# A change to a kernel

A Trainium2 kernel in raw Bass. Each change is traced through the code before it is run; then its result is given, and at the end why.

## The inputs

From the reference program:

~~~python
kernel_name = 'mk_seq_postln_d4_jaxref_r8_6b11e8'
~~~

The reference program's inputs, by name, type and shape:

~~~text
L0_attn_x: float32 [4, 512, 128]
L0_attn_time_decay: float32 [128, 1]
L0_attn_time_first: float32 [128, 1]
L0_attn_time_mix: float32 [1, 1, 128]
L0_attn_Wk: float32 [128, 128]
L0_attn_Wv: float32 [128, 128]
L0_attn_Wr: float32 [128, 128]
L0_attn_Wo: float32 [128, 128]
L0_ffn_W: float32 [8, 128, 128]
L0_ffn_b: float32 [8, 128]
L0_ffn_logits: float32 [8]
L0_ffn_u: float32 [8]
L1_attn_Wq: float32 [8, 8]
L1_attn_Wk: float32 [8, 8]
L1_attn_Wv: float32 [8, 8]
L1_attn_W_out: float32 [128, 128]
L1_attn_b_out: float32 [128]
L1_ffn_gate_w: float32 [8, 128]
L1_ffn_gate_b: float32 [8]
L1_ffn_w1: float32 [8, 128, 176]
L1_ffn_b1: float32 [8, 176]
L1_ffn_w3: float32 [8, 128, 176]
L1_ffn_b3: float32 [8, 176]
L1_ffn_w2: float32 [8, 176, 128]
L1_ffn_b2: float32 [8, 128]
L1_ffn_sw1: float32 [128, 176]
L1_ffn_sb1: float32 [176]
L1_ffn_sw3: float32 [128, 176]
L1_ffn_sb3: float32 [176]
L1_ffn_sw2: float32 [176, 128]
L1_ffn_sb2: float32 [128]
L2_attn_wq: float32 [128, 128]
L2_attn_wk: float32 [128, 128]
L2_attn_wv: float32 [128, 128]
L2_attn_wo: float32 [128, 128]
L2_ffn_ln1_w: float32 [128]
L2_ffn_ln2_w: float32 [128]
L2_ffn_wqkv: float32 [192, 128]
L2_ffn_wo: float32 [128, 128]
L2_ffn_gate_w: float32 [8, 128]
L2_ffn_w13: float32 [8, 512, 128]
L2_ffn_w2: float32 [8, 128, 256]
L3_attn_Wq: float32 [128, 128]
L3_attn_bq: float32 [128]
L3_attn_Wk: float32 [128, 32]
L3_attn_bk: float32 [32]
L3_attn_Wv: float32 [128, 32]
L3_attn_bv: float32 [32]
L3_attn_Wo: float32 [128, 128]
L3_attn_bo: float32 [128]
L3_attn_slopes: float32 [16]
L3_ffn_ln1_g: float32 [128]
L3_ffn_ln1_b: float32 [128]
L3_ffn_w1: float32 [512, 128]
L3_ffn_b1: float32 [512]
L3_ffn_ln2_g: float32 [512]
L3_ffn_ln2_b: float32 [512]
L3_ffn_w2: float32 [128, 512]
L3_ffn_b2: float32 [128]
~~~

## The kernel

This version passes the check below. Parts that the changes do not touch are left out, as marked.

~~~python
from contextlib import ExitStack
import numpy as np
import concourse.bass as bass
from concourse import mybir
F32 = mybir.dt.float32
BF16 = mybir.dt.bfloat16
ALU = mybir.AluOpType
ACT = mybir.ActivationFunctionType
AX_X = mybir.AxisListType.X
AX_XY = mybir.AxisListType.XY
P = 128
NB = 4
T = 512
NT = T // P
H = 16
HD = P // H
GH = 4
NG = H // GH
PARTS = 3
STACK = HD * PARTS * PARTS
ALIBI = 2 * PARTS
ROWS_SHIFT = P - PARTS
VW = 32
E = 8
NGATE = 9
MASKED = -1.0e30
FLT_MAX = 3.0e38
LN_EPS = 1e-5
(L0_MIX, L0_LINEAR, L1_ATTN, L1_MOE, L2_ATTN, L2_GQA, L2_MOE, L3_ATTN, L3_FFN) = range(9)
LAST = L3_FFN
NORMS = {L0_MIX: ("ln",), L0_LINEAR: ("ln",), L1_ATTN: ("ln",), L1_MOE: ("ln",), L2_ATTN: ("ln", "rms"),
         L2_GQA: ("rms",), L2_MOE: ("ln",), L3_ATTN: ("ln", "ln"), L3_FFN: ("ln",)}
# ... lines 33 to 39 stand in the diff
    dict(phase=L2_ATTN, kv=H, scale=HD ** -0.5, causal=True, rope=0, alibi=False),
    dict(phase=L2_GQA, kv=NG, scale=HD ** -0.5, causal=True, rope=1, alibi=False),
    dict(phase=L3_ATTN, kv=NG, scale=1.0, causal=True, rope=None, alibi=True),
]
PREP_USES = [5 if c["rope"] is not None else 3 for c in LAYERS]
PREP_BASE = [sum(NB * n for n in PREP_USES[:i]) for i in range(4)]
CHAINS = [(0,), (1, 2), (3,)]
_WHOLE = [(t, [j]) for t in range(NT) for j in range(GH)]
_CAUSAL = [(t, [j]) for t in range(2) for j in range(GH)] + [(2, [0, 1]), (2, [2, 3]), (3, [0, 1, 2, 3])]
ST_ITEMS = [_CAUSAL if c["causal"] else _WHOLE for c in LAYERS]
S_ITEMS = [[(NT - 1 - t, js) for t, js in _CAUSAL] if c["causal"] else _WHOLE for c in LAYERS]
NI = [len(x) for x in S_ITEMS]
ITEM_BASE = [sum(NB * NG * n for n in NI[:i]) for i in range(4)]
S_ORDER = [[0, 1, 5] * 5 + [1] if n == 16 else ([0, 1, 5] * 4)[:n] for n in NI]
def s_back(L, i):
# ... lines 55 to 63 left out
    before = chain[at - 1] if at else None
    after = chain[at + 1] if at + 1 < len(chain) else None
    is_first, is_last = isinstance(b, int) and b == 0, isinstance(b, int) and b == NB - 1
    last_block = None if is_first and before is None else (before, NB - 1) if is_first else (L, b - 1)
    next_block = None if is_last and after is None else (after, 0) if is_last else (L, b + 1)
    prev = (L, b, g - 1) if g else last_block and (*last_block, NG - 1)
    follow = (L, b, g + 1) if g < NG - 1 else next_block and (*next_block, 0)
    ahead = (L, b, g + 2) if g < 2 else next_block and (*next_block, g - 2)
    return prev, follow, ahead, next_block if g == 0 else None, last_block
NORM_BESIDE, LINEAR_SUM_BESIDE, LINEAR_NORM_BESIDE = 0, 5, 7
XT_BESIDE, LINEAR_BESIDE, LINEAR_XT_BESIDE = 3, 4, 11
SHIFT_BESIDE = {0: 7, 1: 4, 3: 4}
AFTER = {L1_MOE: 1, L2_MOE: 3}
PE_START = {L1_MOE: {0: 0, 1: 1, 2: 2, 3: 3, 4: 4}, L2_MOE: {0: 0, 1: 1, 2: 2}}
DVE_START = {L1_MOE: {0: 0, 1: 1, 2: 2, 3: 3}, L2_MOE: {3: 2}}
ACT_START = {L1_MOE: {4: ["v"], 6: ["q0"], 7: ["q1"], 8: ["k0"], 9: ["k1"]}, L2_MOE: {1: ["q"], 2: ["k"], 6: ["q1"], 8: ["k1"]}}
PE_PREP = {True: {0: 0, 2: 1, 4: 2, 6: 3, 8: 4}, False: {0: 0, 2: 1, 4: 2}}
DVE_PREP = {True: {0: 0, 2: 1, 4: 2, 6: 3}, False: {5: 2}}
ACT_PREP = {True: {0: ["xts"], 4: ["q0"], 6: ["q1"], 8: ["v", "k0"], 9: ["k1"]},
# ... lines 83 to 94 stand in the diff
BEFORE = {L1_MOE: 0, L2_MOE: 2}
MOE_CHUNKS = {L1_MOE: 13, L2_MOE: 16}
MOE_BASE = {L1_MOE: 0, L2_MOE: NB * 13}
W_COLS, _at = {}, 0
for _n, _w in [("l0_k", P), ("l0_v", P), ("l0_r", P), ("l0_o", P), ("l1_out", P),
               ("l2_q", P), ("l2_qs", P), ("l2_k", P), ("l2_ks", P), ("l2_v", P), ("l2_o", P),
               ("g_q", P), ("g_qs", P), ("g_k", 32), ("g_ks", 32), ("g_v", 32), ("g_o", P),
               ("l3_q", P), ("l3_k", 32), ("l3_v", 32), ("l3_o", P), ("l1_gate", E), ("l2_gate", E)]:
    W_COLS[_n] = (_at, _at + _w)
    _at += _w
W_TOTAL = _at
C_COLS, _at = {}, 0
for _n, _w in [("decay", 1), ("first", 1), ("mix", 1), ("ln1_w", 1), ("ln2_w", 1), ("bq", 1), ("bk", 1),
               ("f_ln1_g", 1), ("f_ln1_b", 1), ("f_ln2_g", 4), ("f_ln2_b", 4), ("m_b1", 13), ("m_b3", 13)]:
# ... lines 109 to 137 left out
def end_at(L, b):
    return EARLIER if is_last(b) and any(L == c[-1] for c in CHAINS) else LATER
def at_least(eng, sem, count):
    if isinstance(count, int) and count <= 0:
        return
    eng.wait_ge(sem, count)
def build(nc, d):
    ctx = ExitStack()
    with ctx:
        def sb(name, shape, dt=F32):
            return ctx.enter_context(nc.sbuf_tensor(name, shape, dt))
        def sem(name):
            return ctx.enter_context(nc.semaphore(name))
# ... lines 151 to 179 left out
        QS = sb("QS", [P, H, T], BF16)
        KS = sb("KS", [P, H, T], BF16)
        PQ = sb("PQ", [P, PARTS, T], BF16)
        PK = sb("PK", [P, PARTS, T], BF16)
        QF = sb("QF", [P, T])
        KF = sb("KF", [P, T])
        RA = sb("RA", [P, 2, T])
        SA = sb("RB", [P, 2, T + 1])
        RB = SA[:, :, 0:T]
        W0 = RA[:, :, :].rearrange("p a (n d) -> p (a n) d", d=P)
        VST = sb("VST", [P, NT, P])
        VA = sb("VA", [P, NT, H, VW])
        PT = [sb(f"PT{i}", [P, GH, T]) for i in range(2)]
        M = [sb(f"M{i}", [P, NT * GH]) for i in range(2)]
        MR = sb("MR", [P, NT * GH])
        MS = [sb(f"MS{i}", [P, NT, PARTS, GH], BF16) for i in range(2)]
# ... lines 196 to 204 stand in the diff
        slope_p = sb("slope_p", [H, PARTS], BF16)
        slope_w = sb("slope_w", [H, PARTS, T], BF16)
        YB = sb("YB", [P, NT, P])
        N1 = sb("N1", [P, NT, P])
        N2 = sb("N2", [P, NT, P])
        ST = sb("ST", [P, NT, 6])
        MV = sb("MV", [P, NT, 2])
        MS2 = sb("MS2", [P, NT])
        VE = sb("VE", [P, NT])
        RSTD = sb("RSTD", [P, NT])
        neg_half = sb("neg_half", [P, NT])
        bqs = sb("bqs", [P, 1])
        GL = sb("GL", [P, NB * NT, E])
        GE = sb("GE", [P, NB * NT, E])
# ... lines 219 to 222 left out
        GW = sb("GW", [P, NB * NT, NGATE])
# ... lines 224 to 243 left out
        qt0 = S1[0]
        LD_1 = 16 * (4 + 3 * H + 4)
        ld_c, ld_w0 = sem("load_first"), sem("load_l0_weights")
        ld_x, ld_0, ld_w, ld_1, ld_m1, ld_m2, ld_f = (sem("load_" + n) for n in
                                                      ("x", "l0", "weights", "l1", "moe1", "moe2", "ffn"))
        pool_const = sem("pool_const")
        pool_passed, pe_passed, dve_passed, sp_passed = sem("pool_passed"), sem("pe_passed"), sem("dve_passed"), sem("sp_passed")
        y_ready, y_added, var_ready, rstd_ready, normed, x_saved, xt_ready, xt_evac, out_done = (sem(n) for n in (
            "pe_y", "dve_y_added", "dve_var", "pool_rstd", "dve_normed", "pool_x_saved", "pe_xt", "act_xt", "dma_out"))
        z_sem, z2_sem, sel_ready, xm0_ready, xm_ready, kvr_ready, km_ready, ke_ready, rwkv_ready = (sem(n) for n in (
            "act_z", "dve_z", "dve_sel", "pool_xm0", "dve_xm", "pe_kvr", "dve_km", "act_ke", "dve_rwkv"))
        c0a, c0b, sg_ready = sem("act_cols0"), sem("dve_cols0"), sem("act_sigmoid")
        kv_ready, wkv_ready, gated = sem("dve_kv"), sem("dve_wkv"), sem("pool_gated")
        (proj_ready, prep_evac, parts_ready, parts_stored, v_placed, s_ready, max_done, m_split, mt_ready, m_evac,
         st_ready, exp_done, pv_done, o_evac, xts_ready, alibi_rows) = (sem(n) for n in (
# ... lines 259 to 266 stand in the diff
        stack_landed = [sem(f"dma_stack{g}") for g in range(NG)]
        shift_landed = [sem(f"dma_shift{i}") for i in range(2)]
        (lg_ready, gm_ready, ge_ready, gw_ready, gt_ready, gt_evac, rwb_ready, ab_ready, a_evac, u_ready, s1_ready,
         h_ready, yc_done) = (sem(n) for n in (
             "pe_logits", "dve_gmax", "act_gexp", "dve_gates", "pe_gates_t", "act_gates_t", "pool_rwb", "pe_ab", "act_a", "dve_u",
             "act_silu", "dve_h", "pe_chunk"))
        gates_placed, summed = sem("pool_gates"), sem("dve_summed")
        (qs_ready, qm_ready, fu_ready, fb_ready, fg_ready, fv_ready, fr_ready, fn_ready, ft_ready, ft_evac) = (sem(n) for n in (
            "dve_absum", "pe_absum", "pe_up", "dve_up", "act_gelu", "dve_fvar", "pool_frstd", "dve_fnorm", "pe_ft", "act_ft"))
# ... lines 276 to 282 stand in the diff
            return CC[0:rows, C_COLS[name][0] + i:C_COLS[name][0] + i + 1]
        def rc(name):
            return RC[:, R_COLS[name][0]:R_COLS[name][1]]
        def blk(t, b):
            return t[:, b * T:(b + 1) * T] if isinstance(b, int) else t[:, bass.ds(b * T, T)]
        def tiles(ap, n=NT):
            return ap.rearrange("p (a b) -> p a b", a=n)
        Y = bank[6]
        block = ctx.enter_context(nc.Block())
        NEXT_BIAS = {L0_MIX: lambda: BSEL[:, :], L0_LINEAR: lambda: rc("b_out"), L2_MOE: lambda: rc("bo"),
                     L3_ATTN: lambda: rc("f_b2")}
        def attn_weights(L):
            return [(WQKV1[:, 0, :], None, WQKV1[:, 1, :], None, WQKV1[:, 2, :], wc("l1_out")),
                    (wc("l2_q"), wc("l2_qs"), wc("l2_k"), wc("l2_ks"), wc("l2_v"), wc("l2_o")),
                    (wc("g_q"), wc("g_qs"), wc("g_k"), wc("g_ks"), wc("g_v"), wc("g_o")),
# ... lines 298 to 304 left out
        def item(L, b, g, i=0):
# ... lines 306 to 314 left out
        def xt_bank(p, b):
            here = p in (L1_ATTN, L2_ATTN, L2_GQA, L3_ATTN) and not (is_last(b) and p != L2_ATTN)
            return bank[6] if here else bank[7]
# ... lines 318 to 338 left out
        def _(sp):
# ... lines 340 to 354 left out
            for i, n in enumerate(("l1_wq", "l1_wk", "l1_wv")):
                for h in range(H):
                    sp.dma_start(WQKV1[h * HD:(h + 1) * HD, i, h * HD:(h + 1) * HD], d[n]).then_inc(ld_1, 16)
# ... lines 358 to 368 left out
            def store_parts(L, b):
                B = b + NB * L
                nk = LAYERS[L]["kv"] * HD
                for g in range(NG):
                    at_least(sp, stack_landed[g], B * 32)
                at_least(sp, parts_ready, B * 2 + 1)
                for j in range(PARTS):
                    sp.dma_start(bass.AP(tensor=scr_q, offset=j * T, ap=[[9 * T, P], [3 * T, 3], [1, T]]),
                                 PQ[:, :, :]).then_inc(parts_stored, 16)
                at_least(sp, parts_ready, B * 2 + 2)
                for i in range(PARTS):
                    sp.dma_start(bass.AP(tensor=scr_k, offset=3 * i * T, ap=[[9 * T, nk], [T, 3], [1, T]]),
                                 PK[0:nk, :, :]).then_inc(parts_stored, 16)
                at_least(sp, parts_stored, (B + 1) * 96)
            def load_stack(L, b, g):
# ... lines 384 to 388 left out
                sp.dma_start(QS[0:STACK, g * GH:(g + 1) * GH, :],
                             bass.AP(tensor=scr_q, offset=g * GH * STACK * T, ap=[[T, STACK], [STACK * T, GH], [1, T]])
                             ).then_inc(stack_landed[g], 16)
                n = GH if LAYERS[L]["kv"] == H else 1
                sp.dma_start(KS[0:STACK, g * n:(g + 1) * n, :],
                             bass.AP(tensor=scr_k, offset=g * n * STACK * T, ap=[[T, STACK], [STACK * T, n], [1, T]])
# ... lines 395 to 399 left out
                                 MSB[g % 2][i * GH:(i + 1) * GH, :]).then_inc(shift_landed[g % 2], 16)
            def passed(b):
                if not isinstance(b, int):
                    sp.sem_inc(sp_passed, 1)
            def store_o(L, b, g):
                sp.wait_ge(o_evac, U(L, b, g) + 1)
                passed(b)
                if g == 0:
                    at_least(sp, o_landed, (b + NB * L) * 32)
                    passed(b)
                sp.dma_start(bass.AP(tensor=scr_o, offset=g * P * T, ap=[[T, P], [1, T]]), OT[:, :]).then_inc(o_stored, 16)
            def load_o(L, b):
                B = b + NB * L
                sp.wait_ge(o_stored, (U(L, b, NG - 1) + 1) * 16)
# ... lines 414 to 432 stand in the diff
                    sp.wait_ge(st_ready, ITEM_BASE[L])
                    for i in range(PARTS):
                        for k in range(2):
                            r = STACK + 2 * i + k
                            sp.dma_start(QS[r:r + 1, :, :], slope_w[:, i, :]).then_inc(alibi_rows, 16)
                    sp.dma_start(KS[STACK:STACK + ALIBI, 0:NG, :], d["kpos"]).then_inc(alibi_rows, 16)
                if starts_chain(L):
                    store_parts(L, 0)
                    for g in range(3):
                        load_stack(L, 0, g)
                    load_shift(L, 0, 0)
                def unit(L, b, g):
                    prev, follow, ahead, prep, end = neighbours(L, b, g)
                    if g == 0:
                        load_stack(L, b, 3)
                    if g >= 2 and ahead:
                        load_stack(ahead[0], ahead[1], g - 1)
                    if prev:
                        store_o(*prev)
                    if follow:
                        load_shift(*follow)
                    if end and g == 0:
                        load_o(*end)
# ... lines 456 to 470 stand in the diff
            sp.dma_start(MW1[:, :], d["m2_w1"]).then_inc(ld_m2, 16)
            sp.dma_start(MW3[:, :], d["m2_w3"]).then_inc(ld_m2, 16)
            sp.dma_start(MW2[:, :, :], d["m2_w2"]).then_inc(ld_m2, 16)
            attention_sp(2)
            attention_sp(3)
            with sp.Fori(0, NB) as b:
                sp.wait_ge(normed, b + 4 * LAST + 1)
                sp.dma_start(d["out"][bass.ds(b, 1)].rearrange("a (t p) c -> p (a t) c", p=P), N1[:, :, :]).then_inc(out_done, 16)
            sp.wait_ge(out_done, 16 * NB)
        @block.gpsimd
        def _(pool):
            g = nc.gpsimd
            def wait(sem, count):
                at_least(pool, sem, count)
                if not isinstance(count, int):
                    pool.sem_inc(pool_passed, 1)
# ... lines 487 to 492 left out
            def shifted(b):
# ... lines 494 to 496 left out
                xs = XTP[:, b, 0:T] if isinstance(b, int) else XTP[:, bass.ds(b, 1), 0:T].rearrange("p a b -> p (a b)")
                g.tensor_tensor(XM0, xs, cols0[:, 0:1].to_broadcast([P, T]), ALU.mult).then_inc(xm0_ready, 1)
# ... lines 499 to 504 left out
            g.memset(VA[:, :, :, HD:HD + 1], 1.0)
            g.memset(RWT[:, :], 0.0).then_inc(pool_const, 1)
            pool.drain()
            def rstd(idx, eps):
                wait(var_ready, idx + 1)
                g.tensor_scalar(VE[:, :], MS2[:, :], eps, 1.0, ALU.add, ALU.mult)
                pool.drain()
                g.tensor_tensor(RSTD[:, :], VE[:, :], neg_half[:, :], ALU.pow).then_inc(rstd_ready, 1)
            def post_root(p, b):
                n0 = norm_index(p, b)
                if p == L2_GQA:
                    wait(var_ready, n0 + 1)
                    g.tensor_copy(blk(X1, b), YB[:, :, :].rearrange("p a b -> p (a b)")).then_inc(x_saved, 1)
                rstd(n0, LN_EPS)
            def post_save(p, b):
# ... lines 520 to 523 left out
                wait(normed, pi + 1) if len(NORMS[p]) == 1 else wait(var_ready, n0 + 2)
                if p in NEXT_BIAS:
                    if p == L0_MIX:
                        wait(sel_ready, 1)
# ... lines 528 to 537 left out
            def layer0_pool(b):
# ... lines 539 to 544 left out
                wait(wkv_ready, b + 1)
                wait(sg_ready, b + 1)
                g.tensor_tensor(KV, KV, SG, ALU.mult).then_inc(gated, 1)
# ... lines 548 to 551 left out
            def prep_pool(L, b):
                B = b + NB * L
# ... lines 554 to 556 left out
                nk = c["kv"] * HD
                for i, (f, parts, n) in enumerate(((QF, PQ, P), (KF, PK, nk))):
                    x = "qk"[i]
                    if rope:
                        wait(prep_evac, base + 2 * i + 2)
                        g.tensor_tensor(f[0:n, :], RA[0:n, i, :], RB[0:n, i, :], ALU.add).then_inc(rotated, 1)
                        pool.drain()
                    else:
                        wait(prep_evac, base + i + 1)
                    wait(cast_done, B * 4 + 1 + CASTS[rope].index(x + "0" if rope else x))
                    g.tensor_tensor(RA[0:n, i, :], f[0:n, :], parts[0:n, 0, :], ALU.subtract).then_inc(rest_ready, 1)
                    wait(cast_done, B * 4 + 1 + CASTS[rope].index(x + "1"))
                    pool.drain()
                    g.tensor_tensor(parts[0:n, 2, :], RA[0:n, i, :], parts[0:n, 1, :], ALU.subtract).then_inc(parts_ready, 1)
            def place_v(L, b, gg):
                c = LAYERS[L]
                n = GH if c["kv"] == H else 1
                wait(prep_evac, (b + 1) * PREP_USES[L] + PREP_BASE[L])
                wait(pv_done, (U(L, b, gg) - 3) * NT)
                g.tensor_copy(VA[:, :, gg * n:(gg + 1) * n, 0:HD],
                              VST[:, :, gg * n * HD:(gg + 1) * n * HD].rearrange("p t (h e) -> p t h e", e=HD)
                              ).then_inc(v_placed, 1)
            def shift(L, b, gg):
                m = M[gg % 2][:, :].rearrange("p (t j) -> p t j", j=GH)
                r = MR[:, :].rearrange("p (t j) -> p t j", j=GH)
                to = MS[gg % 2]
                wait(max_done, item(L, b, gg, NI[L]))
                wait(mt_ready, U(L, b, gg) - 1)
                g.tensor_copy(to[:, :, 0, :], m)
                pool.drain()
                g.tensor_tensor(r, m, to[:, :, 0, :], ALU.subtract)
                pool.drain()
                g.tensor_copy(to[:, :, 1, :], r)
                pool.drain()
                g.tensor_tensor(to[:, :, 2, :], r, to[:, :, 1, :], ALU.subtract).then_inc(m_split, 1)
            def start_pool(L):
                if L:
                    prep_pool(L, 0)
                for gg in range(3):
# ... lines 596 to 605 stand in the diff
                    shift(L, 0, 0)
                    shift(L, 0, 1)
                def unit(L, b, gg):
                    prev, follow, ahead, prep, end = neighbours(L, b, gg)
                    if gg == 0:
                        place_v(L, b, 3)
                    if prep:
                        prep_pool(*prep)
                    if gg == 1 and end:
                        scale_o(*end)
                        post_root(LAYERS[end[0]]["phase"], end[1])
                    if gg == 2 and end:
                        post_save(LAYERS[end[0]]["phase"], end[1])
                    if gg == 2 and ahead:
# ... lines 620 to 626 left out
            def moe_pool(p):
                def body(b):
                    if p == L1_MOE:
                        wait(gt_evac, b * 2 + 2)
                        if not is_first(b):
                            wait(y_ready, b + NB * p)
                        g.tensor_copy(RWB[:, :], blk(RW9, b)).then_inc(rwb_ready, 1)
                    else:
                        pool.wait_ge(gw_ready, gate_part(p, int(is_last(b))) + 1)
                        if not is_first(b):
                            wait(summed, b * E)
                        here = GW[:, b * NT:(b + 1) * NT, 0:E] if isinstance(b, int) else GW[:, bass.ds(b * NT, NT), 0:E]
                        g.tensor_copy(gates_here[:, :, :], here).then_inc(gates_placed, 1)
                    if is_first(b):
                        scale_o(BEFORE[p], NB - 1)
                        post(LAYERS[BEFORE[p]]["phase"], NB - 1)
# ... lines 643 to 657 left out
            def ffn_root(b):
                wait(fv_ready, b + 1)
                g.tensor_scalar(FVE[:, :], FMS[:, :], LN_EPS, 1.0, ALU.add, ALU.mult)
# ... lines 661 to 673 left out
        def _(act):
# ... lines 675 to 692 left out
            a.activation(cols0[:, 3:4], cc("first"), ACT.Exp).then_inc(c0a, 1)
# ... lines 694 to 712 left out
            def prep_act(L, b, what):
                c = LAYERS[L]
                B = b + NB * L
                base = b * PREP_USES[L] + PREP_BASE[L]
                nk = c["kv"] * HD
# ... lines 718 to 726 left out
                elif what == "v":
# ... lines 728 to 730 left out
                    at_least(act, v_placed, B * NG)
                    a.activation(VST[:, :, 0:nk], tiles(prep_bank(L, b, "v")[:, :])[:, :, 0:nk], ACT.Copy).then_inc(prep_evac, 1)
                elif what in ("q", "k"):
                    act.wait_ge(proj_ready, base + i + 1)
                    at_least(act, parts_ready, B * 2 - 1 + i)
                    at_least(act, parts_stored, B * 96)
                    if c["alibi"]:
                        k = dict(func=ACT.Identity, scale=HD ** -0.5 if i == 0 else 1.0, bias=bqs[:, :] if i == 0 else cc("bk", rows=n))
                    else:
                        k = dict(func=ACT.Copy)
                    a.activation(parts[0:n, 0, :], prep_bank(L, b, what)[0:n, :], **k).then_inc(cast_done, 1)
                    a.activation(f[0:n, :], prep_bank(L, b, what)[0:n, :], **k).then_inc(prep_evac, 1)
                elif what[1] == "0":
                    act.wait_ge(rotated, b * 2 + (NB * 2 * (L - 1) + i + 1))
                    at_least(act, parts_stored, B * 96)
                    a.activation(parts[0:n, 0, :], f[0:n, :], ACT.Copy).then_inc(cast_done, 1)
                else:
                    act.wait_ge(rest_ready, B * 2 + i + 1)
# ... lines 749 to 754 left out
            def o_out(L, u, g):
                act.wait_ge(pv_done, (u + 1) * NT)
                at_least(act, o_stored, u * 16)
                a.activation(OT[:, :], bank[4][:, :], ACT.Copy).then_inc(o_evac, 1)
            def attention_act(L):
# ... lines 760 to 764 left out
                def unit(L, b, g):
                    u = U(L, b, g)
                    prev, follow, ahead, prep, end = neighbours(L, b, g)
                    for i, (kt, js) in enumerate(ST_ITEMS[L]):
# ... lines 769 to 782 left out
                        if end and (g, i) == end_at(L, b)["out"]:
                            xt_out(LAYERS[end[0]]["phase"], end[1])
                        if L in GATED_BY and is_last(b) and (g, i) == GATES_AT:
# ... lines 786 to 793 left out
            def moe_act(p):
                L = BEFORE[p]
                n = MOE_CHUNKS[p]
                def body(b):
                    k0 = b * n + MOE_BASE[p]
                    for c in range(n):
# ... lines 800 to 808 left out
                        if is_first(b):
                            if c == LAST_OUT_AT:
# ... lines 811 to 845 left out
        def _(dve):
# ... lines 847 to 854 left out
            def norm(kind, src, dst, idx, first):
                stats(src)
                if kind == "ln":
                    v.tensor_copy(MS2[:, :], MV[:, :, 1]).then_inc(var_ready, 1)
                else:
                    v.tensor_tensor(MS2[:, :], MV[:, :, 0], MV[:, :, 0], ALU.mult)
                    dve.drain()
                    v.tensor_tensor(MS2[:, :], MS2[:, :], MV[:, :, 1], ALU.add).then_inc(var_ready, 1)
            def scale(kind, src, dst, idx):
                dve.wait_ge(rstd_ready, idx + 1)
                for i in range(NT):
                    if kind == "ln":
                        r = v.tensor_scalar(dst[:, i, :], src[:, i, :], MV[:, i, 0:1], RSTD[:, i:i + 1], ALU.subtract, ALU.mult)
                    else:
                        r = v.tensor_scalar(dst[:, i, :], src[:, i, :], RSTD[:, i:i + 1], None, ALU.mult)
# ... lines 870 to 886 left out
            def post_stats(p, b):
                norm(NORMS[p][0], YB, N1, 0, True)
# ... lines 889 to 895 left out
            def post_stats2(p, b):
                if len(NORMS[p]) == 2:
                    norm(NORMS[p][1], N1, N2, 1, False)
# ... lines 899 to 901 left out
            def mixed(b):
                xb = XTP[:, b, 1:T + 1] if isinstance(b, int) else XTP[:, bass.ds(b, 1), 1:T + 1].rearrange("p a b -> p (a b)")
                dve.wait_ge(xm0_ready, b + 1)
                v.scalar_tensor_tensor(XM, xb, cc("mix"), XM0, ALU.mult, ALU.add).then_inc(xm_ready, 1)
            dve.wait_ge(ld_c, 32)
            v.tensor_scalar(cols0[:, 0:1], cc("mix"), -1.0, 1.0, ALU.mult, ALU.add).then_inc(c0b, 1)
# ... lines 908 to 913 left out
            def pick():
# ... lines 915 to 922 left out
                v.scalar_tensor_tensor(sel0[:, 7, :], sel0[:, 6, :], sel0[:, 4, 3:4], rev[:, :], ALU.is_ge, ALU.mult)
# ... lines 924 to 928 left out
                for i in range(E):
                    b0 = rc("l0_b")[:, i * P:(i + 1) * P]
                    if i == 0:
                        v.tensor_scalar(WSEL[:, :], W0[:, 0, :], sel0[:, 8, 0:1], None, ALU.mult)
                        r = v.tensor_scalar(BSEL[:, :], b0, sel0[:, 8, 0:1], None, ALU.mult)
                    else:
                        v.scalar_tensor_tensor(WSEL[:, :], W0[:, i, :], sel0[:, 8, i:i + 1], WSEL[:, :], ALU.mult, ALU.add)
                        r = v.scalar_tensor_tensor(BSEL[:, :], b0, sel0[:, 8, i:i + 1], BSEL[:, :], ALU.mult, ALU.add)
# ... lines 937 to 939 left out
            def layer0_dve(b):
# ... lines 941 to 948 left out
                v.tensor_tensor(KV, KE, bank[1][:, :], ALU.mult).then_inc(kv_ready, 1)
                dve.drain()
                for i, src in enumerate((KV, KE)):
                    v.tensor_tensor_scan(SA[:, i, 1:T + 1], cols0[:, 2:3].to_broadcast([P, T]), src, 0.0, ALU.mult, ALU.add)
# ... lines 953 to 960 left out
                v.scalar_tensor_tensor(KV, KV, cols0[:, 3:4], SA[:, 0, 0:T], ALU.mult, ALU.add).then_inc(wkv_ready, 1)
                v.scalar_tensor_tensor(KE, KE, cols0[:, 3:4], SA[:, 1, 0:T], ALU.mult, ALU.add)
# ... lines 963 to 965 left out
                v.reciprocal(KE, KE)
# ... lines 967 to 971 left out
                v.tensor_tensor(RWKV, KV, KE, ALU.mult).then_inc(rwkv_ready, 1)
# ... lines 973 to 980 left out
            def prep_dve(L, b, i):
                c = LAYERS[L]
                B = b + NB * L
                base = b * PREP_USES[L] + PREP_BASE[L]
                what = prep_uses(L)[i]
                nk = c["kv"] * HD
                if what == "v":
                    if c["alibi"]:
                        dve.wait_ge(proj_ready, base + i + 1)
                        at_least(dve, v_placed, B * NG)
                        v.tensor_tensor(VST[:, :, 0:nk], tiles(prep_bank(L, b, "v")[:, :])[:, :, 0:nk],
                                        rc("bv").rearrange("p (a b) -> p a b", a=1).to_broadcast([P, NT, nk]), ALU.add).then_inc(prep_evac, 1)
                elif c["rope"] is not None:
# ... lines 994 to 996 left out
                    at_least(dve, parts_ready, B * 2 - 1 + k)
                    v.tensor_tensor((RB if sw else RA)[0:n, k, :], prep_bank(L, b, what)[0:n, :], tables[0:n, c["rope"], int(sw), :],
                                    ALU.mult).then_inc(prep_evac, 1)
            def reduce(L, b, g, i):
                t, js = S_ITEMS[L][i]
                kl = k_to(L, t)
                dve.wait_ge(s_ready, item(L, b, g, i) + 1)
                if i == 0:
                    at_least(dve, m_split, U(L, b, g) - 1)
                if masked_by_reduce(L, t):
                    at = t * GH + js[0]
                    if not isinstance(b, int):
                        dve.sem_inc(dve_passed, 1)
                    v.tensor_tensor_reduce(masked_scores[S_ORDER[L][i]][:, 0:kl], bank[S_ORDER[L][i]][:, 0:kl], maskw[:, T - kl:T], -1.0, FLT_MAX,
                                           ALU.add, ALU.min, M[g % 2][:, at:at + 1]).then_inc(max_done, 1)
# ... lines 1012 to 1022 stand in the diff
                if starts_chain(L):
                    for g in range(2):
                        for i in range(NI[L]):
                            reduce(L, 0, g, i)
                            if g == 0 and i == NORM_BESIDE:
                                post_norm(L0_MIX if L == 0 else p - 1, NB - 1)
                                post_stats2(L0_MIX if L == 0 else p - 1, NB - 1)
                            if g == 0 and L == 0 and i == LINEAR_SUM_BESIDE:
                                post_sum(L0_LINEAR, NB - 1)
                                post_stats(L0_LINEAR, NB - 1)
                            if g == 0 and L == 0 and i == LINEAR_NORM_BESIDE:
                                post_norm(L0_LINEAR, NB - 1)
                                post_stats2(L0_LINEAR, NB - 1)
                def unit(L, b, g):
                    u = U(L, b, g)
                    prev, follow, ahead, prep, end = neighbours(L, b, g)
                    for i in range(NI[L]):
                        if ahead and i < NI[ahead[0]]:
                            reduce(*ahead, i)
                        if prep:
# ... lines 1043 to 1050 stand in the diff
                            post_stats(LAYERS[end[0]]["phase"], end[1])
                        if end and (g, i) == end_at(L, b)["norm"]:
                            post_norm(LAYERS[end[0]]["phase"], end[1])
                        if end and (g, i) == end_at(L, b)["stats2"]:
                            post_stats2(LAYERS[end[0]]["phase"], end[1])
                        if end and (g, i) == end_at(L, b)["norm2"]:
                            post_norm2(LAYERS[end[0]]["phase"], end[1])
                        if L == 3 and is_last(b) and (g, i) == TERNARY_ABS_AT:
                            ternary_sums()
                        if L == 3 and is_last(b) and (g, i) == TERNARY_AT:
                            ternary()
                        if L == 0 and is_last(b) and (g, i) == SLOPES_AT:
                            slopes()
                        if L in GATED_BY and is_last(b):
                            if (g, i) == GATES_AT:
                                gates(GATED_BY[L], 0)
                            if GATED_BY[L] == L1_MOE and g == 3 and i in GATES_T_AT:
                                gates_out(GATED_BY[L], GATES_T_AT[i], bank[0])
                                gates_out(GATED_BY[L], GATES_T_AT[i], bank[1], True)
                sequence(L, unit, dve.Fori)
            def top(src, onehot, tmp, mx):
# ... lines 1072 to 1077 left out
                v.tensor_tensor(tmp, tmp, rev[:, :].rearrange("p (a b) -> p a b", a=1).to_broadcast([P, n, E]), ALU.mult)
# ... lines 1079 to 1083 left out
            def gates(p, part, steps=range(3)):
# ... lines 1085 to 1095 left out
                if 1 in steps:
# ... lines 1097 to 1099 left out
                    v.reciprocal(mx, mx)
                    dve.drain()
                    v.tensor_tensor(ge, ge, bc(mx), ALU.mult)
# ... lines 1103 to 1109 left out
                if 2 in steps:
                    v.scalar_tensor_tensor(gb, go, MASKED, gb, ALU.mult, ALU.add)
# ... lines 1112 to 1118 left out
                    v.tensor_tensor(w, ge, go, ALU.mult)
                    dve.drain()
                    if p == L2_MOE:
                        v.tensor_reduce(mx, w, AX_X, ALU.add)
                        dve.drain()
                        v.reciprocal(mx, mx)
                        dve.drain()
                        v.tensor_tensor(w, w, bc(mx), ALU.mult).then_inc(gw_ready, 1)
# ... lines 1127 to 1141 left out
            def add_expert(b, e):
# ... lines 1143 to 1145 left out
                for i in range(NT):
                    y, gate = bank[4 + e % 2][:, i * P:(i + 1) * P], gates_here[:, i, e:e + 1]
                    if e == 0:
                        k = v.tensor_scalar(routed[:, i, :], y, gate, None, ALU.mult)
                    else:
                        k = v.scalar_tensor_tensor(routed[:, i, :], y, gate, routed[:, i, :], ALU.mult, ALU.add)
                k.then_inc(summed, 1)
                dve.drain()
            def moe_dve(p):
                n = MOE_CHUNKS[p]
                before = LAYERS[BEFORE[p]]["phase"]
                def body(b):
                    k0 = b * n + MOE_BASE[p]
                    first = isinstance(b, int) and b == 0
                    for c in range(n):
                        dve.wait_ge(a_evac, k0 + c + 1)
                        if p == L1_MOE:
                            at_least(dve, s1_ready, b * n + c + 1 - back(p, c, 2))
                            v.scalar_tensor_tensor(U1[c % 2], bank[2 + c % 2][:, :], cc("m_b3", c), A1[c % 2], ALU.add, ALU.mult).then_inc(u_ready, 1)
                            dve.wait_ge(s1_ready, b * n + c + 1)
                        at_least(dve, yc_done, k0 + c + 1 - back(p, c, NH1[p]))
                        if p == L1_MOE:
                            v.tensor_tensor(H1[c % NH1[p]], bank[4 + c % 2][:, :], S1[c % 2], ALU.mult).then_inc(h_ready, 1)
                        else:
                            v.tensor_tensor(H1[c % NH1[p]], bank[2 + c % 2][:, :], A1[c % 2], ALU.mult).then_inc(h_ready, 1)
                            if c >= 4 and c % 2 == 0:
                                add_expert(b, c // 2 - 2)
# ... lines 1173 to 1180 stand in the diff
                        if c == (LAST_NORM_AT if first else NORM_AT):
                            post_norm(*end)
                            post_stats2(*end)
                        if first and LATE_GATES_AT <= c < LATE_GATES_AT + 3:
                            gates(p, 1, [c - LATE_GATES_AT])
                        if p == L1_MOE and first and c == LATE_T_AT:
                            gates_out(p, NB - 1, bank[7])
                            gates_out(p, NB - 1, bank[7], True)
                        if is_last(b) and c in DVE_START[p]:
                            prep_dve(AFTER[p], 0, DVE_START[p][c])
                for_inner_blocks(dve, body)
                if p == L2_MOE:
                    add_expert(NB - 1, E - 2)
                    add_expert(NB - 1, E - 1)
# ... lines 1195 to 1201 left out
            def ternary():
                w2 = FW2[:, :, :].rearrange("p a b -> p (a b)")
                dve.wait_ge(qm_ready, 1)
                v.tensor_scalar(qa[:, 0, 2:4], bank[5][:, 0:2], 1.0 / (T * P), 1e-5, ALU.mult, ALU.max).then_inc(qm_used, 1)
                dve.drain()
                v.reciprocal(qa[:, 0, 4:6], qa[:, 0, 2:4])
                dve.drain()
                v.reciprocal(qa[:, 0, 6:8], qa[:, 0, 4:6])
                dve.drain()
                for i, w in enumerate((FW1[:, :], w2)):
                    v.tensor_scalar(qt0[:, :], w, qa[:, 0, 4 + i:5 + i], 12582912.0, ALU.mult, ALU.add)
# ... lines 1213 to 1215 left out
                    v.tensor_scalar(qt0[:, :], qt0[:, :], -1.0, qa[:, 0, 6 + i:7 + i], ALU.max, ALU.mult)
# ... lines 1217 to 1223 left out
            def slopes():
                dve.wait_ge(ld_f, 48)
                v.tensor_scalar(bqs[:, :], cc("bq"), HD ** -0.5, None, ALU.mult)
# ... lines 1227 to 1234 left out
                v.tensor_copy(slope_w[:, :, :], slope_p[:, :].rearrange("p (a b) -> p a b", b=1).to_broadcast([H, PARTS, T])).then_inc(slope_ready, 1)
# ... lines 1236 to 1249 left out
                    v.bn_stats(FST[:, i, :], HG[b % 2][:, i, :])
                dve.drain()
                for i in range(NT):
                    v.bn_aggr(FMV[:, i, :], FST[:, i, :])
                dve.drain()
                v.tensor_copy(FMS[:, :], FMV[:, :, 1]).then_inc(fv_ready, 1)
            def ffn_norm(b):
                dve.wait_ge(fr_ready, b + 1)
                for i in range(NT):
                    r = v.tensor_scalar(HG[b % 2][:, i, :], HG[b % 2][:, i, :], FMV[:, i, 0:1], FRSTD[:, i:i + 1], ALU.subtract, ALU.mult)
                r.then_inc(fn_ready, 1)
            for b in range(NB + 1):
                if b > 0:
                    ffn_norm(b - 1)
# ... lines 1264 to 1270 stand in the diff
                else:
                    post_sum(LAST, b - 2)
                    post_stats(LAST, b - 2)
                if b < NB:
                    ffn_stats(b)
                if b == 1:
                    post_norm(L3_ATTN, NB - 1)
                    post_stats2(L3_ATTN, NB - 1)
                    post_norm2(L3_ATTN, NB - 1)
                elif b > 1:
                    post_norm(LAST, b - 2)
            post_sum(LAST, NB - 1)
            post_stats(LAST, NB - 1)
            post_norm(LAST, NB - 1)
        @block.tensor
        def _(pe):
            mm = nc.tensor.matmul
            tr = nc.tensor.transpose
            def xt(p, b, to):
# ... lines 1290 to 1318 left out
            def layer0_pe(b):
                if not is_first(b):
                    mix_y(b - 1)
                    xt(L0_MIX, b - 1, bank[7])
# ... lines 1323 to 1330 left out
                if not is_first(b):
                    xt(L0_LINEAR, b - 1, bank[7])
            def prep_pe(L, b, i):
                c = LAYERS[L]
                B = b + NB * L
# ... lines 1336 to 1408 left out
            def attention_pe(L):
                c = LAYERS[L]
                p = c["phase"]
                if starts_chain(L):
# ... lines 1413 to 1417 left out
                    for g in range(2):
                        for i in range(NI[L]):
# ... lines 1420 to 1425 left out
                            if g == 0 and i == XT_BESIDE:
                                xt(L0_MIX if L == 0 else p - 1, NB - 1, bank[7])
                            if g == 0 and L == 0 and i == LINEAR_BESIDE:
                                linear_y(NB - 1)
                            if g == 0 and L == 0 and i == LINEAR_XT_BESIDE:
                                xt(L0_LINEAR, NB - 1, bank[7])
                def unit(L, b, g):
                    u = U(L, b, g)
                    prev, follow, ahead, prep, end = neighbours(L, b, g)
                    for i in range(NI[L]):
# ... lines 1436 to 1449 left out
                        if end and (g, i) == Y_AT:
                            pe.wait_ge(prep_evac, preps_before(L, b))
                            pe.wait_ge(ao_ready, end[1] + NB * end[0] + 1)
                            y_out(AOT, attn_weights(end[0])[5], end[1], LAYERS[end[0]]["phase"])
                        if end and (g, i) == end_at(L, b)["xt"]:
                            xt(LAYERS[end[0]]["phase"], end[1], bank[6])
# ... lines 1456 to 1459 left out
                        if L in GATED_BY and is_last(b):
                            if g == 2 and i in LOGITS_AT:
                                logits(GATED_BY[L], LOGITS_AT[i], bank[5])
                            if GATED_BY[L] == L1_MOE and g == 3 and i in GATES_T_AT:
                                gates_t(GATED_BY[L], GATES_T_AT[i], bank[0])
                                gates_t(GATED_BY[L], GATES_T_AT[i], bank[1], True)
# ... lines 1466 to 1471 left out
            def last_y(L):
                pe.wait_ge(ao_ready, NB * L + NB)
                pe.wait_ge(m_evac, U(L, NB - 1, NG - 1) + 1)
                y_out(AOT, attn_weights(L)[5], NB - 1, LAYERS[L]["phase"], bank[7])
# ... lines 1476 to 1478 left out
            def logits(p, b, to):
                pe.wait_ge(xt_evac, NB * (p - 1) + b + 1)
                first = 0 if b < GATED_FIRST else b
                if b == 0:
                    pe.wait_ge(max_done, ITEM_BASE[BEFORE[p]] + NB * NG * NI[BEFORE[p]])
                for i in range(b * NT, (b + 1) * NT):
                    at = (i - first * NT) * E
# ... lines 1486 to 1501 left out
            def moe_pe(p):
                L = BEFORE[p]
# ... lines 1504 to 1547 left out
                def body(b):
                    first = isinstance(b, int) and b == 0
                    for c in range(n):
                        if c == 0 and not first:
                            down(b - 1, n - 2)
                        up(b, c)
                        if c == 1 and not first:
# ... lines 1555 to 1562 left out
                        if first:
                            if c == LAST_Y_AT:
                                last_y(L)
                            if c == LAST_XT_AT:
                                xt(LAYERS[L]["phase"], NB - 1, bank[7])
# ... lines 1568 to 1572 left out
                        elif c == XT_AT:
                            if is_last(b):
                                pe.wait_ge(prep_evac, PREP_BASE[AFTER[p]] + PREP_USES[AFTER[p]])
                            xt(p, b - 1, bank[7])
# ... lines 1577 to 1615 left out
            for b in range(NB + 1):
# ... lines 1617 to 1620 left out
                if b == 2:
                    xt(L3_ATTN, NB - 1, bank[7])
# ... lines 1623 to 1625 left out
def _rotary(interleaved):
    freqs = np.float32(1.0) / np.float32(10000.0) ** (np.arange(0, HD, 2, dtype=np.float32) / np.float32(HD))
    angle = np.arange(T, dtype=np.float32)[None, :] * freqs[:, None].astype(np.float32)
    ch = np.arange(P) % HD
    f = ch // 2 if interleaved else ch % (HD // 2)
    sign = np.where((ch % 2 == 0) if interleaved else (ch < HD // 2), -1.0, 1.0).astype(np.float32)
    return np.stack([np.cos(angle)[f], np.sin(angle)[f] * sign[:, None]]).astype(np.float32)
def _swap(n, interleaved):
    ch = np.arange(n)
    return ch ^ 1 if interleaved else ch ^ (HD // 2)
def kernel(**inputs):
# ... lines 1637 to 1662 left out
    cols = {"decay": a["L0_attn_time_decay"], "first": a["L0_attn_time_first"], "mix": a["L0_attn_time_mix"],
# ... lines 1664 to 1703 left out
    arrays["slopes"] = c(a["L3_attn_slopes"].reshape(H, 1))
    pad = np.zeros((P - STACK, H, T))
# ... lines 1706 to 1712 left out
    d = {n: nc.dram_tensor("in_" + n, v.shape, mybir.dt.from_np(v.dtype), kind="ExternalInput").ap() for n, v in arrays.items()}
    d["out"] = nc.dram_tensor("out_x", (NB, T, P), F32, kind="ExternalOutput").ap()
# ... lines 1715 to 1717 left out
~~~

## The check

Each version is built for the chip and then run in the instruction-level simulator with its race detector on. The run must end, and the outputs must be finite and agree with the reference within bounds. A version can fail by a data race, a semaphore race, a deadlock, NaN or inf, wrong values, a read of memory that it has not written, or a refusal by the build. The simulator fills memory that was never written with NaN and refuses most reads of bytes that still belong to an earlier tile.

## Change 1, to the kernel above

~~~diff
--- before.py
+++ after.py
@@ -33,7 +33,8 @@
 NH1 = {L1_MOE: 5, L2_MOE: 4}
 SUM_AT, NORM_AT, XT_AT, XT_OUT_AT = {L1_MOE: 1, L2_MOE: 2}, 3, 5, 5
 DOWN_AT = 3
-LAST_R_AT, LAST_Y_AT, LAST_SUM_AT, LAST_NORM_AT, LAST_XT_AT, LAST_OUT_AT = 1, 5, 5, 7, 8, 8
+LAST_R_AT = {2: (0, 1), 3: (2, 3)}
+LAST_Y_AT, LAST_SUM_AT, LAST_NORM_AT, LAST_XT_AT, LAST_OUT_AT = 5, 5, 7, 8, 8
 NORM_BASE = [sum(NB * len(NORMS[q]) for q in range(p)) for p in range(9)]
 LAYERS = [
     dict(phase=L1_ATTN, kv=H, scale=P ** -0.5, causal=False, rope=None, alibi=False),
@@ -83,12 +84,13 @@
             False: {0: ["xts"], 1: ["q"], 3: ["k"], 4: ["q1"], 5: ["v"], 6: ["k1"]}}
 CASTS = {True: ["q0", "q1", "k0", "k1"], False: ["q", "k", "q1", "k1"]}
 SHIFT_T_AT, O_OUT_AT = 3, 3
-RECIP_AT, Y_AT, Y_SUM_AT, Y_STATS_AT = (1, 0), (1, 9), (1, 10), (1, 10)
-LATER = dict(norm=(2, 3), stats2=(2, 5), norm2=(3, 3), xt=(3, 6), out=(3, 7))
-EARLIER = dict(norm=(2, 3), stats2=(2, 3), norm2=(2, 6), xt=(2, 8), out=(2, 9))
+RECIP_AT = {(1, 0): 0, (1, 1): 1, (1, 2): 2, (1, 3): 3}
+Y_AT, Y_SUM_AT, Y_STATS_AT = (1, 7), (1, 8), (1, 8)
+LATER = dict(norm=(2, 2), stats2=(2, 5), norm2=(3, 3), xt=(3, 6), out=(3, 7))
+EARLIER = dict(norm=(2, 2), stats2=(2, 2), norm2=(2, 4), xt=(2, 6), out=(2, 7))
 GATED_FIRST = NB - 1
-LOGITS_AT, GATES_AT = {4: 0, 6: 1, 10: 2}, (3, 0)
-GATES_T_AT = {9: 0, 11: 1, 13: 2}
+LOGITS_AT, GATES_AT = {2: 0, 4: 1, 9: 2}, (2, 9)
+GATES_T_AT = {5: 0, 7: 1, 9: 2}
 TERNARY_ABS_AT, TERNARY_SUM_AT, TERNARY_AT, SLOPES_AT = (2, 0), (2, 1), (2, 8), (3, 12)
 LATE_LOGITS_AT, LATE_GATES_AT, LATE_T_AT = 9, 9, 12
 GATED_BY = {0: L1_MOE, 2: L2_MOE}
@@ -196,9 +198,7 @@
         MSB = [sb(f"MSB{i}", [PARTS * GH, T], BF16) for i in range(2)]
         OT = sb("OT", [P, T])
         OU = sb("OU", [P, T])
-        sums = sb("sums", [P, H * T // P])
-        recips = sb("recips", [P, H * T // P])
-        recips_wide = sb("recips_wide", [P, T])
+        OS = sb("OS", [P, T])
         AOT = sb("AOT", [P, T])
         slope = sb("slope", [H, 1])
         slope_r = sb("slope_r", [H, 1])
@@ -259,8 +259,7 @@
              "pe_proj", "prep_evac", "pool_parts", "dma_parts", "pool_v", "pe_scores", "dve_max", "dve_shift",
              "pe_shift", "act_shift", "pe_scores_t", "act_exp", "pe_pv", "act_o",
              "pool_xts", "dma_alibi"))
-        o_stored, o_landed, recip_done, recip_stored, recip_landed, ao_ready = (sem(n) for n in (
-            "dma_o_stored", "dma_o_landed", "dve_recip", "dma_recip_stored", "dma_recip_landed", "pool_ao"))
+        o_stored, o_landed, recip_done, ao_ready = (sem(n) for n in ("dma_o_stored", "dma_o_landed", "dve_recip", "pool_ao"))
         qm_used, tern_ready = sem("dve_absum_used"), sem("dve_ternary")
         slope_ready = sem("dve_slope")
         rotated, rest_ready, cast_done = sem("pool_rotated"), sem("pool_rest"), sem("act_cast")
@@ -276,7 +275,6 @@
         scr_q = nc.dram_tensor("scr_q", [H * STACK * T], BF16, kind="Internal").ap().tensor
         scr_k = nc.dram_tensor("scr_k", [H * STACK * T], BF16, kind="Internal").ap().tensor
         scr_o = nc.dram_tensor("scr_o", [NG * P * T], F32, kind="Internal").ap().tensor
-        scr_r = nc.dram_tensor("scr_r", [H * T], F32, kind="Internal").ap().tensor
         def wc(name):
             return WC[:, W_COLS[name][0]:W_COLS[name][1]]
         def cc(name, i=0, rows=P):
@@ -414,19 +412,8 @@
                 passed(b)
                 at_least(sp, ao_ready, B)
                 passed(b)
-                sp.dma_start(sums[:, :], bass.AP(tensor=scr_o, offset=HD * T, ap=[[32 * T, H], [T // HD, HD], [1, T // HD]])).then_inc(o_landed, 16)
+                sp.dma_start(OS[:, :], bass.AP(tensor=scr_o, offset=HD * T, ap=[[32 * T, H], [0, HD], [1, T]])).then_inc(o_landed, 16)
                 sp.dma_start(OU[:, :], bass.AP(tensor=scr_o, offset=0, ap=[[32 * T, H], [T, HD], [1, T]])).then_inc(o_landed, 16)
-            def store_recip(L, b):
-                B = b + NB * L
-                sp.wait_ge(recip_done, B + 1)
-                passed(b)
-                at_least(sp, recip_landed, B * 16)
-                passed(b)
-                sp.dma_start(bass.AP(tensor=scr_r, offset=0, ap=[[T // HD, P], [1, T // HD]]), recips[:, :]).then_inc(recip_stored, 16)
-            def load_recip(L, b):
-                sp.wait_ge(recip_stored, (b + NB * L + 1) * 16)
-                passed(b)
-                sp.dma_start(recips_wide[:, :], bass.AP(tensor=scr_r, offset=0, ap=[[T, H], [0, HD], [1, T]])).then_inc(recip_landed, 16)
             def attention_sp(L):
                 if LAYERS[L]["alibi"]:
                     sp.wait_ge(slope_ready, 1)
@@ -456,15 +443,10 @@
                     if prep:
                         store_parts(*prep)
                         load_stack(*prep, 0)
-                    if end and g == 1:
-                        store_recip(*end)
-                        load_recip(*end)
                 sequence(L, unit, sp.Fori)
                 if ends_chain(L):
                     store_o(L, NB - 1, NG - 1)
                     load_o(L, NB - 1)
-                    store_recip(L, NB - 1)
-                    load_recip(L, NB - 1)
             attention_sp(0)
             attention_sp(1)
             sp.wait_ge(xt_evac, 4 * (L1_MOE + 1))
@@ -596,10 +578,9 @@
                     place_v(L, 0, gg)
             def scale_o(L, b):
                 B = b + NB * L
-                wait(o_landed, (B + 1) * 32)
-                wait(recip_landed, (B + 1) * 16)
+                wait(recip_done, (B + 1) * NT)
                 wait(y_ready, b + NB * LAYERS[L]["phase"])
-                g.tensor_tensor(AOT[:, :], OU[:, :], recips_wide[:, :], ALU.mult).then_inc(ao_ready, 1)
+                g.tensor_tensor(AOT[:, :], OU[:, :], OS[:, :], ALU.mult).then_inc(ao_ready, 1)
             def attention_pool(L):
                 p = LAYERS[L]["phase"]
                 if starts_chain(L):
@@ -1012,11 +993,11 @@
                     return
                 v.tensor_reduce(M[g % 2][:, t * GH + js[0]:t * GH + js[-1] + 1], tiles(bank[S_ORDER[L][i]][:, 0:kl * len(js)], len(js)),
                                 AX_X, ALU.max, negate=True).then_inc(max_done, 1)
-            def recip(L, b):
-                B = b + NB * L
-                dve.wait_ge(o_landed, (B + 1) * 32)
-                at_least(dve, recip_stored, B * 16)
-                v.reciprocal(recips[:, :], sums[:, :]).then_inc(recip_done, 1)
+            def recip(L, b, i):
+                if i == 0:
+                    dve.wait_ge(o_landed, (b + NB * L + 1) * 32)
+                here = OS[:, i * P:(i + 1) * P]
+                v.reciprocal(here, here).then_inc(recip_done, 1)
             def attention_dve(L):
                 c = LAYERS[L]
                 p = c["phase"]
@@ -1043,8 +1024,8 @@
                             at = DVE_PREP[LAYERS[prep[0]]["rope"] is not None]
                             if i in at:
                                 prep_dve(*prep, at[i])
-                        if end and (g, i) == RECIP_AT:
-                            recip(*end)
+                        if end and (g, i) in RECIP_AT:
+                            recip(*end, RECIP_AT[g, i])
                         if end and (g, i) == Y_SUM_AT:
                             post_sum(LAYERS[end[0]]["phase"], end[1])
                         if end and (g, i) == Y_STATS_AT:
@@ -1173,8 +1154,9 @@
                             elif c in (0, 2) and not first:
                                 add_expert(b - 1, E - 2 + c // 2)
                         end = (before, NB - 1) if first else (p, b - 1)
-                        if first and c == LAST_R_AT:
-                            recip(BEFORE[p], NB - 1)
+                        if first and c in LAST_R_AT:
+                            for i in LAST_R_AT[c]:
+                                recip(BEFORE[p], NB - 1, i)
                         if c == (LAST_SUM_AT if first else SUM_AT[p]):
                             post_sum(*end, bank[7] if first else Y)
                             post_stats(*end)
@@ -1264,7 +1246,8 @@
                 if b < NB:
                     ffn_bias(b)
                 if b == 0:
-                    recip(3, NB - 1)
+                    for i in range(NT):
+                        recip(3, NB - 1, i)
                 elif b == 1:
                     post_sum(L3_ATTN, NB - 1, bank[7])
                     post_stats(L3_ATTN, NB - 1)
~~~

### Trace

1. Hunks in order.
- Constants: `LAST_R_AT` becomes `{2: (0, 1), 3: (2, 3)}`. `RECIP_AT` becomes four places (1,0) to (1,3). `Y_AT` moves 9→7 and its sum and stats 10→8. `LATER` and `EARLIER` norm moves to (2,2). `EARLIER` has stats2 (2,2), norm2 (2,4), xt (2,6), out (2,7). Logits move to 2, 4, 9, gates to (2,9), gate transposes to 5, 7, 9.
- Buffers: `sums`, `recips` and `recips_wide` go; `OS` [128,512] fp32 comes.
- Semaphores: `recip_stored`, `recip_landed` and their DRAM scratch go.
- SP: `load_o` loads `OS` by a broadcast; the two recip transfers go.
- Pool: `scale_o` waits `recip_done` at `(B+1)*NT` and multiplies by `OS`.
- DVE: `recip` works in place on 128-column slices; it is called in attention, at two MoE chunks, and in the FFN for all four.

2. Space and names. Removed bytes per partition are 256+256+2048; `OS` adds 2048. SBUF shrinks. No printed line still names a removed buffer or semaphore.

3. Does the new load put the right sum in each partition? Source pattern: `offset=HD * T, ap=[[32 * T, H], [0, HD], [1, T]]`, with H=16, HD=8. Partition h*8+e gets scratch row 32h+8, the column set by `g.memset(VA[:, :, :, HD:HD + 1], 1.0)`. `OU` takes row 32h+e into the same partition. The highest row is 32*15+8=488, inside 512. The step of 0 is on the source, and the Trainium skill (DMA: Bandwidth & Descriptors) lets a source repeat. The values equal those of the old round trip.

4. Can the load of block B+1 overwrite `OS` while block B uses it? SP runs `at_least(sp, ao_ready, B)` before both transfers, where B counts finished blocks. `ao_ready` is raised by the Pool multiply that reads `OS` and `OU`; that multiply waited for all four reciprocals. For B=0 nothing is needed; for B=1 it waits 1; for B=15, 15. Both hazards close on that wait.

5. Can `recip` read before landing? Slice 0 runs `dve.wait_ge(o_landed, (b + NB * L + 1) * 32)`. Two transfers add 16 each, and the next pair is held by `ao_ready`, so 32 means that both are complete. Slices 1 to 3 follow on the same DVE queue behind that wait, and their columns are disjoint: 0–127, 128–255, 256–383, 384–511. No slice reads another's output, so no drain is needed.

6. `scale_o` lost its `o_landed` wait; is `OU` still ordered? DVE passed `o_landed` for both transfers before it issued any reciprocal. Pool waits for 4 counts at B=0, 8 at B=1, 64 at B=15. Each block calls `recip` exactly four times: (1,0..3) once each, or chunks 2 and 3 with two each, or the FFN loop. The chain landing → DVE → Pool covers `OU`. Only DVE raises `recip_done`, and it cannot run into block B+1 before `ao_ready`, so no foreign increment can meet the wait.

7. Scratch reuse: `store_o` for g=0 still waits `o_landed` at `(b + NB * L) * 32`, so scr_o is not overwritten during the loads. The removed `passed` calls stood beside removed waits; no printed line reads `sp_passed`.

8. Can Y at (1,7) deadlock? PE there waits `ao_ready`. Pool needs DVE up to (1,3), whose reduces need scores for items 0 to 3, which PE issues before step 7. `o_landed` needs `o_evac` of the former unit, done in ACT's unit 0. Then DVE (1,8) takes the sum; Pool's `post_root` gives rstd; DVE (2,2) uses it. Pool's later waits in unit 1 do not precede rstd. The step exists in every layer: causal layers have 8+2+1=11 items, the others 16.

9. Bank 6. Y also waits for `preps_before`, and xt in bank 6 comes at (2,6) or later, behind the norm, which follows the sum that read Y. With two norms (layer 3), stats2 at (2,2) feeds Pool's gg=2 work, then norm2 at (2,4), xt (2,6), out (2,7). The order is forward on every engine.

10. Logits at (2,2) use bank 5, and `S_ORDER` item 2 is also bank 5. Is there a collision? The code runs only when `is_last(b)` and L is 0 or 2, each ending its chain; there `next_block` is None, so `ahead` is None for g≥2 and no scores are issued. Block 0's logits also wait `max_done` for every item, raised by DVE at the end of unit 1. The bank is free.

11. Logits for block 2 at (2,9) wait for `xt_evac` of that block. `end_at` gives `EARLIER` here: xt (2,6), out (2,7). ACT reaches step 7 without needing PE step 9. Gates at DVE (2,9) then meet ACT's exponent work at its own (2,9); the order runs PE logits, DVE maximum, ACT, DVE. The inner gate waits are left out, but the printed placements make no cycle.

12. Gate transposes at (3,5), (3,7), (3,9) use banks 0 and 1, with scores finished in unit 1. PE and DVE read the same table, and gates come before them. Only L=0 uses them, with 16 items.

13. MoE: PE `last_y` at chunk 5 waits `ao_ready`; DVE finishes slices at chunk 3, which needs only work of chunks up to 3. The DVE sum at 5 follows. Pool calls `scale_o` after its gate copy, which needs nothing from DVE's chunk 3. In the FFN, the four slices precede `post_sum` at b=1.

14. Weighing: no fault was found. The riskiest new access is Pool reading `OU` and `OS` without its own landing wait; `wait(recip_done, (B + 1) * NT)` closes it through DVE's `o_landed` wait. The next risk is bank 5 at (2,2), closed by the `max_done` wait and the absent `ahead`. The unseen interiors of the gate and PE loops leave some doubt. The forecast is a pass.

Verdict before the run: it passes the check (chance of passing: 83 in 100).

### Result

The version passed the check. It also gave the right result on a Trainium2 chip.

## Why change 1 passed

A near version failed with a data race:

~~~text
RaceCondition: Single-core race (core 0)
READ(OS) without proper synchronization with prior op WRITE(OS) that updates dma_o_landed to 144, but this READ only waited on dma_o_landed >= 128. The prior op is SDMA packets on HWDGE queue of SP (qSPDynamicHW) engines 0,1,2,3,4,5,6,7,8,9,10,11,12,13,14,15 (#251 on engine 0).
Prior Instruction I-466 :  SP DMACopy out=[dt.float32@OS_set:[[512, 128], [1, 1], [1, 512]]] in=[dt.float32@scr_o_set+4096:[[16384, 16], [0, 8], [1, 512]]] queue=qSPDynamicHW mode=Copy oob_is_err=True cce_op=AluOpType.bypass single_packet=False ant_dge_precooked=False  update:S[dma_o_landed]+=16
[cut]
~~~

From that version to this one:

~~~diff
--- before.py
+++ after.py
@@ -85,5 +85,5 @@
 CASTS = {True: ["q0", "q1", "k0", "k1"], False: ["q", "k", "q1", "k1"]}
 SHIFT_T_AT, O_OUT_AT = 3, 3
-RECIP_AT = {(0, 11): 0, (1, 0): 1, (1, 1): 2, (1, 2): 3}
+RECIP_AT = {(1, 0): 0, (1, 1): 1, (1, 2): 2, (1, 3): 3}
 Y_AT, Y_SUM_AT, Y_STATS_AT = (1, 7), (1, 8), (1, 8)
 LATER = dict(norm=(2, 2), stats2=(2, 5), norm2=(3, 3), xt=(3, 6), out=(3, 7))
~~~

The delicate point is that `recip` waits for the load only in slice 0: `if i == 0:` then `dve.wait_ge(o_landed, (b + NB * L + 1) * 32)`. Slices 1 to 3 are covered only because slice 0 runs ahead of them on the DVE queue. So the place of slice 0 must be reached in every layer. `RECIP_AT = {(1, 0): 0, ...}` does this: item 0 exists in every layer, and `_CAUSAL` has 8+2+1 = 11 items.

The near version put slice 0 at (0, 11). Layer 0 has 16 items, so it got there. Causal layers end at item 10, so that key never matched and the wait vanished.

The message fits. The last earlier wait is that of B=3, (3+1)*32 = 128, taken through `LAST_R_AT`. The first load of B=4, layer 1 block 0, raises `dma_o_landed` to 144. The reader is likely the reciprocal of slice 1 at (1, 0); the message does not name it.

The rule that decides, a wait that must be reached before the read, comes from the code. That only the full increment means landed data comes from the Trainium skill (DMA: Bandwidth & Descriptors). In the near version `recip_done` would also gain three counts, not four, per such block; what Pool would then do is not run.

The trace in hindsight. The forecast was right. Step 5 decided it: slices 1 to 3 stand behind the wait of slice 0. Step 6's "exactly four times" and step 8's "causal layers have 8+2+1=11 items, the others 16" supply the reachability that the near version broke, though the trace did not join them to step 5. Recounted: the `OS` and `OU` loads together add 32 per block to `o_landed`, `recip_done` 4, 8 and 64 for B of 0, 1 and 15, highest scratch row 488, removed bytes 2560 against 2048.

Step 14 names Pool's read as riskiest; its chain through DVE holds, but the near failure was likely DVE's own read. Steps 8, 11 and 13 rest partly on left-out PE, ACT and Pool lines; the pass settles those deadlock doubts for the simulator, and the chip run gave the right result.

To carry over. When work is split into slices and only the first slice waits for a DMA, check that the schedule place of that slice exists in every layer, with each layer's own item count, and comes before the other slices.
